# A change to a kernel

A Trainium2 kernel in Tile for eight cores. Each change is traced through the code before it is run; then its result is given, and at the end why.

## The inputs

From the reference program:

~~~python
kernel_name = 'mk_flamingo_gated_d2_seqx_r2_9564f7'
~~~

The reference program's inputs, by name, type and shape, before any split over the cores:

~~~text
x: bfloat16 [2, 1024, 512]
ctx_512: bfloat16 [2, 2048, 256]
g_xattn: bfloat16 [2]
g_ffn: bfloat16 [2]
L0_xattn_Wk: bfloat16 [512, 512]
L0_xattn_bk: bfloat16 [512]
L0_xattn_Wq: bfloat16 [512, 512]
L0_xattn_bq: bfloat16 [512]
L0_xattn_Wv: bfloat16 [512, 512]
L0_xattn_bv: bfloat16 [512]
L0_xattn_Wck: bfloat16 [256, 512]
L0_xattn_bck: bfloat16 [512]
L0_xattn_Wcq: bfloat16 [512, 512]
L0_xattn_bcq: bfloat16 [512]
L0_xattn_Wcv: bfloat16 [256, 512]
L0_xattn_bcv: bfloat16 [512]
L0_xattn_Wp: bfloat16 [512, 512]
L0_xattn_bp: bfloat16 [512]
L0_ffn_Ws: bfloat16 [512, 8]
L0_ffn_bs: bfloat16 [8]
L0_ffn_W1: bfloat16 [8, 512, 2048]
L0_ffn_b1: bfloat16 [8, 2048]
L0_ffn_W2: bfloat16 [8, 2048, 512]
L0_ffn_b2: bfloat16 [8, 512]
L1_xattn_Wq: bfloat16 [512, 512]
L1_xattn_bq: bfloat16 [512]
L1_xattn_Wk: bfloat16 [256, 512]
L1_xattn_bk: bfloat16 [512]
L1_xattn_Wv: bfloat16 [256, 512]
L1_xattn_bv: bfloat16 [512]
L1_xattn_Wo: bfloat16 [512, 512]
L1_xattn_bo: bfloat16 [512]
L1_ffn_Wr: bfloat16 [512, 8]
L1_ffn_W1: bfloat16 [8, 512, 2048]
L1_ffn_b1: bfloat16 [8, 2048]
L1_ffn_W2: bfloat16 [8, 2048, 512]
L1_ffn_b2: bfloat16 [8, 512]
~~~

## The kernel

This version passes the check below.

~~~python
import concourse.bass as bass
from concourse import mybir
from concourse.kernels.custom_comms.mesh import tile_mesh_allgather_device, tile_mesh_alltoall_device
BF = mybir.dt.bfloat16
F32 = mybir.dt.float32
I32 = mybir.dt.int32
ACTF = mybir.ActivationFunctionType
OP = mybir.AluOpType
AX = mybir.AxisListType
RG = [list(range(8))]
ALL = ("core_a", "core_b", "hbm")
HG = ("core_b", "hbm")
SCALE = 1.0 / (32.0 ** 0.5)
EPS = 1e-5
PE, ACT = mybir.EngineType.PE, mybir.EngineType.Activation
NSUB = 32
NROUND = 5
BOUND = 1e18
def input_shard_spec():
    spec = {"x": ("core_a", None, None), "ctx_512": ("core_a", None, None)}
    for n in ("Wk", "Wq", "Wv", "Wck", "Wcq", "Wcv"):
        spec["L0_xattn_" + n] = (None, HG)
    for n in ("bk", "bq", "bv", "bck", "bcq", "bcv"):
        spec["L0_xattn_" + n] = (HG,)
    for l in ("L0", "L1"):
        spec[l + "_ffn_W1"] = (ALL, None, None)
        spec[l + "_ffn_W2"] = (ALL, None, None)
        spec[l + "_ffn_b1"] = (ALL, None)
        spec[l + "_ffn_b2"] = (ALL, None)
    return spec
class K:
    pass
def kernel(tc, ins, outs):
    nc = tc.nc
    s = K()
    s.tc, s.nc, s.ins = tc, nc, ins
    order = tc.manual_schedule(engines={PE, ACT})
    with tc.sbuf_pool(name="perm", bufs=1) as perm, tc.psum_pool(name="ps", bufs=1) as ps, order:
        s.perm, s.ps, s.out = perm, ps, outs[0]
        s.res = perm.tile([128, 2, 512], F32, name="res")
        with tc.sbuf_pool(name="kv1", bufs=1) as kv1:
            s.kv1 = kv1
            s.k1T = kv1.tile([128, 4, 2048], BF, name="k1T")
            s.v1 = kv1.tile([128, 16, 512], BF, name="v1")
            s.spare = []
            with tc.sbuf_pool(name="a0", bufs=1) as a0:
                attn0(s, a0)
            with tc.sbuf_pool(name="m0", bufs=1) as m0:
                moe(s, m0, 0, 256, ACTF.Gelu_apprx_tanh)
            with tc.sbuf_pool(name="a1", bufs=1) as a1:
                attn1(s, a1)
        with tc.sbuf_pool(name="m1", bufs=1) as m1:
            moe(s, m1, 1, 512, ACTF.Gelu)
def bank(s, n):
    if n % 4 < 2:
        return psum(s, "S", [128, 2, 512], bufs=2)[:, 0, :]
    return psum(s, "YD"[n % 4 - 2], [128, 512])[:]
def idle_work(s, n, eng=None):
    for _ in range(min(n, len(s.spare))):
        s.spare.pop(0)(eng or s.nc.scalar)
def keep_warm(s, n):
    if n:
        t = psum(s, "Y", [128, 512])
    for _ in range(n):
        s.nc.tensor.matmul(t[:], lhsT=s.ones[:, 0:128], rhs=s.ones[:], start=True, stop=True)
def columns(s, t, lhsT, rhs, start, stop):
    for r in range(0, 128, 32):
        s.nc.tensor.matmul(t[r : r + 32], lhsT=lhsT[:, r : r + 32], rhs=rhs, start=start, stop=stop, tile_position=(0, r), skip_group_check=True)
def psum(s, tag, shape, dt=F32, bufs=1):
    return s.ps.tile(shape, dt, name=tag, tag=tag, bufs=bufs)
def band(s, name, dt, fill, op, keep, dims=(128,), step=1):
    nc = s.nc
    t = s.perm.tile([128, *dims], dt, name=name)
    nc.gpsimd.memset(t[:], keep)
    pat = [[step, dims[0]]] + [[0, d] for d in dims[1:]]
    nc.gpsimd.affine_select(out=t[:], in_=t[:], compare_op=op, fill=fill, base=0, pattern=pat, channel_multiplier=-1)
    return t
URGENT = ("L0_xattn_bq", "L0_xattn_bk", "L0_xattn_bcq", "L0_xattn_bck", "L0_xattn_bv", "L0_xattn_bcv")
LATER = ("L0_xattn_bp", "L1_xattn_bo", "L1_xattn_bq", "L1_xattn_bk", "L1_xattn_bv", "L0_ffn_b1", "L1_ffn_b1")
def bias_rows(s, names, eng, nm):
    rows = s.perm.tile([56, 128], BF, name="brows" + nm)
    at = {}
    r = 0
    for n in names:
        a = s.ins[n]
        a = a[0] if "b1" in n else a[:]
        c = a.shape[0] // 128
        eng.dma_start(out=rows[r : r + c, :], in_=a.rearrange("(n p) -> n p", p=128))
        at[n] = r
        r += c
    return rows, r, at
def bias_cols(s, rows, r, at, nm):
    pb = psum(s, "m", [128, 64], BF, bufs=2)
    s.nc.tensor.transpose(pb[:, 0:r], rows[0:r, :], s.ident[0:r, 0:r])
    t = s.perm.tile([128, 56], F32, name="bT" + nm)
    s.nc.vector.tensor_copy(t[:, 0:r], pb[:, 0:r])
    for n in at:
        s.bcol[n] = (t, at[n])
def consts(s):
    nc, perm = s.nc, s.perm
    s.bcol = {}
    s.ones = perm.tile([128, 512], BF, name="ones")
    nc.vector.memset(s.ones[:], 1.0)
    s.zero = perm.tile([1, 512], BF, name="zero")
    nc.vector.memset(s.zero[:], 0.0)
    s.ones_f = perm.tile([128, 128], F32, name="ones_f")
    nc.vector.memset(s.ones_f[:], 1.0)
    s.nhalf = perm.tile([128, 8], F32, name="nhalf")
    nc.vector.memset(s.nhalf[:], -0.5)
    s.dstep = perm.tile([128, NSUB - 1], F32, name="dstep")
    nc.vector.memset(s.dstep[:], -32.0)
    for lo, hi, d in ((1, 3, 2.0**-9), (3, 4, 2.0**-8), (5, 6, 2.0**-7), (9, 10, 2.0**-6), (17, 18, 2.0**-5)):
        nc.vector.memset(s.dstep[:, lo - 1 : hi - 1], -32.0 * (1.0 - d))
    s.ident = band(s, "ident", BF, 0.0, OP.is_equal, 1.0)
    s.causal = band(s, "causal", BF, 0.0, OP.is_ge, 3.0e38)
def small_loads(s):
    nc, perm, ins = s.nc, s.perm, s.ins
    s.late = bias_rows(s, LATER, nc.sync, "1")
    g = perm.tile([1, 4], BF, name="gates")
    nc.sync.dma_start(out=g[0:1, 0:2], in_=ins["g_xattn"][:].unsqueeze(0))
    nc.sync.dma_start(out=g[0:1, 2:4], in_=ins["g_ffn"][:].unsqueeze(0))
    s.g = g
    s.row = {}
    for n in ("L0_xattn_bp", "L1_xattn_bo", "L0_ffn_b2", "L1_ffn_b2", "L0_ffn_bs"):
        a = ins[n]
        d = a.shape[-1]
        t = perm.tile([1, d], BF, name="row_" + n)
        nc.sync.dma_start(out=t[:], in_=a[:] if len(a.shape) == 2 else a[:].unsqueeze(0))
        s.row[n] = t
def consts_late(s):
    nc, perm, ins = s.nc, s.perm, s.ins
    s.causalT = band(s, "causalT", BF, 3.0e38, OP.is_gt, -3.0e38)
    s.upper = band(s, "upper", BF, 0.0, OP.is_gt, 1.0)
    s.pick = band(s, "pick", BF, 0.0, OP.is_equal, 1.0, (16, 128))
    s.iota = perm.tile([128, 512], BF, name="iota")
    nc.gpsimd.iota(s.iota[:], pattern=[[1, 512]], base=-256, channel_multiplier=0, allow_small_or_imprecise_dtypes=True)
    s.kidx = perm.tile([128, 4], F32, name="kidx")
    nc.gpsimd.iota(s.kidx[:], pattern=[[128, 4]], base=-256, channel_multiplier=1, allow_small_or_imprecise_dtypes=True)
    s.cidx = perm.tile([128, NSUB - 1, 16], BF, name="cidx")
    nc.gpsimd.iota(s.cidx[:], pattern=[[1, NSUB - 1], [0, 16]], base=1, channel_multiplier=0, allow_small_or_imprecise_dtypes=True)
def gates_row(s):
    s.gt = s.perm.tile([1, 4], F32, name="gt")
    s.nc.scalar.activation(s.gt[:], s.g[:], ACTF.Tanh)
def gates(s):
    nc, perm = s.nc, s.perm
    pg = psum(s, "m", [128, 4], F32, bufs=2)
    nc.tensor.matmul(pg[:], lhsT=s.ones_f[0:1, :], rhs=s.gt[:], start=True, stop=True)
    s.gate = perm.tile([128, 4], F32, name="gate")
    nc.vector.tensor_copy(s.gate[:], pg[:])
def bias(s, n, i=0):
    t, c = s.bcol[n]
    return t[:, c + i : c + i + 1]
def load_w(s, pool, n, kc, m, eng=None, tag=None):
    t = pool.tile([128, kc, m], BF, name="w_" + n, tag=tag or "w_" + n)
    a = s.ins[n]
    a = a[0] if len(a.shape) == 3 else a[:]
    (eng or s.nc.sync).dma_start(out=t[:], in_=a.rearrange("(c p) m -> p c m", p=128))
    return t
def ln_coef(s, pool, x, n, nm):
    nc = s.nc
    st = pool.tile([128, n, 6], F32, name="st" + nm)
    mv = pool.tile([128, n, 2], F32, name="mv" + nm)
    ve = pool.tile([128, n], F32, name="ve" + nm)
    rs = pool.tile([128, n], F32, name="rs" + nm)
    for i in range(n):
        nc.vector.bn_stats(st[:, i, :], x[:, i, :])
    for i in range(n):
        nc.vector.bn_aggr(mv[:, i, :], st[:, i, :])
    nc.vector.tensor_scalar_add(ve[:], mv[:, :, 1], EPS)
    nc.gpsimd.tensor_tensor(rs[:], ve[:], s.nhalf[:, 0:n], OP.pow)
    return mv, rs
def ln_stat(s, pool, i, nm):
    if i == 0:
        s.st = pool.tile([128, 2, 6], F32, name="st" + nm)
        s.mv = pool.tile([128, 2, 2], F32, name="mv" + nm)
        s.ve = pool.tile([128, 2], F32, name="ve" + nm)
        s.rs = pool.tile([128, 2], F32, name="rs" + nm)
    s.nc.vector.bn_stats(s.st[:, i, :], s.res[:, i, :])
    s.nc.vector.bn_aggr(s.mv[:, i, :], s.st[:, i, :])
    s.nc.vector.tensor_scalar_add(s.ve[:, i : i + 1], s.mv[:, i, 1:2], EPS)
    s.nc.gpsimd.tensor_tensor(s.rs[:, i : i + 1], s.ve[:, i : i + 1], s.nhalf[:, 0:1], OP.pow)
def router_weights(s, l, pool):
    nc = s.nc
    w, bn, ws = ((s.wp, "L0_xattn_bp", s.ws[0]), (s.wo1, "L1_xattn_bo", s.ws[1]))[l]
    wT = s.kv1.tile([128, 4, 512], BF, name=f"wT{l}", tag="wT")
    hl = s.perm.tile([128, 2, 4, 8], BF, name=f"hl{l}")
    k = s.perm.tile([128, 24], F32, name=f"rk{l}")
    s.router[l] = (hl, k)
    bb = pool.tile([128, 4, 128], BF, name=f"bb{l}")
    def turn(jp):
        t = psum(s, "m", [128, 2, 512], BF, bufs=2)
        for jj in range(2):
            for c in range(4):
                nc.tensor.transpose(t[:, jj, 128 * c : 128 * c + 128], w[:, c, 256 * jp + 128 * jj : 256 * jp + 128 * jj + 128], s.ident[:])
        (nc.scalar.copy if l else nc.vector.tensor_copy)(wT[:, 2 * jp : 2 * jp + 2, :], t[:])
        if jp == 0:
            bt, bc = s.bcol[bn]
            nc.vector.tensor_copy(bb[:], bt[:, bc : bc + 4].unsqueeze(2).broadcast_to([128, 4, 128]))
    def mult():
        t = psum(s, "m", [128, 64], bufs=2)
        for c in range(4):
            for j in range(4):
                nc.tensor.matmul(t[:, 8 * c : 8 * c + 8], lhsT=wT[:, j, 128 * c : 128 * c + 128], rhs=ws[:, j, :], start=j == 0, stop=j == 3)
        for j in range(4):
            nc.tensor.matmul(t[:, 32:40], lhsT=s.ones[:, 0:128], rhs=ws[:, j, :], start=j == 0, stop=j == 3)
        for j in range(4):
            nc.tensor.matmul(t[:, 40:48], lhsT=bb[:, j, :], rhs=ws[:, j, :], start=j == 0, stop=j == 3)
        nc.tensor.matmul(t[:, 48:56], lhsT=s.ones[0:1, 0:128], rhs=s.row["L0_ffn_bs"][:], start=True, stop=True)
        nc.vector.tensor_copy(k[:], t[:, 32:56])
        hi = hl[:, 0, :, :].rearrange("p c e -> p (c e)")
        nc.vector.tensor_copy(hi, t[:, 0:32])
        nc.vector.tensor_tensor(hl[:, 1, :, :].rearrange("p c e -> p (c e)"), t[:, 0:32], hi, OP.subtract)
    return [lambda: turn(0), lambda: turn(1), mult]
def router_old(s, l, pool, parts):
    nc = s.nc
    xT = [pool.tile([128, 4, 256], BF, name=f"roT{l}{u}") for u in range(len(parts))]
    def turn(u):
        t = psum(s, "m", [128, 4, 256], BF, bufs=2)
        for i in range(2):
            for c in range(4):
                nc.tensor.transpose(t[:, c, 128 * i : 128 * i + 128], parts[u][:, i, 128 * c : 128 * c + 128], s.ident[:])
        nc.vector.tensor_copy(xT[u][:], t[:])
    def mult():
        t = psum(s, "m", [128, 2, 8], bufs=2)
        n = 4 * len(parts)
        for i in range(2):
            for q in range(n):
                nc.tensor.matmul(t[:, i, :], lhsT=xT[q // 4][:, q % 4, 128 * i : 128 * i + 128], rhs=s.ws[l][:, q % 4, :], start=q == 0, stop=q == n - 1)
        s.old = s.perm.tile([128, 2, 8], F32, name=f"old{l}")
        k = s.router[l][1]
        nc.vector.scalar_tensor_tensor(s.old[:], k[:, 8:16].unsqueeze(1).broadcast_to([128, 2, 8]), s.gate[:, l : l + 1], t[:], OP.mult, OP.add)
    return [lambda u=u: turn(u) for u in range(len(parts))] + [mult]
def router_raw(s, l, yT):
    nc = s.nc
    hl = s.router[l][0]
    t = psum(s, "m", [128, 2, 8], bufs=2)
    for i in range(2):
        for q in range(8):
            nc.tensor.matmul(t[:, i, :], lhsT=yT[:, q % 4, 128 * i : 128 * i + 128], rhs=hl[:, q // 4, q % 4, :], start=q == 0, stop=q == 7)
    s.raw = s.perm.tile([128, 2, 8], F32, name="raw")
    nc.vector.scalar_tensor_tensor(s.raw[:], t[:], s.gate[:, l : l + 1], s.old[:], OP.mult, OP.add)
def inverse(s, pool, d, nm, chk, then=None):
    nc = s.nc
    dT = pool.tile([128, 16, 32], F32, name="dT" + nm)
    nc.vector.transpose(dT[:].rearrange("p a b -> p (a b)"), d)
    r = pool.tile([128, 16], F32, name="rT" + nm)
    nc.vector.reciprocal(r[:], dT[:, :, 0])
    jk = pool.tile([128, 16], F32, name="jk" + nm)
    nc.vector.scalar_tensor_tensor(jk[:], dT[:, :, 0], 1.0, r[:], OP.mult, OP.max, accum_out=chk)
    if then is not None:
        then()
    rb = pool.tile([128, 16, 32], F32, name="rB" + nm)
    nc.vector.tensor_copy(rb[:], r[:].unsqueeze(2).broadcast_to([128, 16, 32]))
    rc = pool.tile([128, 512], F32, name="rc" + nm)
    nc.vector.transpose(rc[:], rb[:].rearrange("p a b -> p (a b)"))
    return rc
def guard_flag(s, P, chk, n):
    nc = s.nc
    jk = P.tile([128, n], F32, name="okj")
    ok = P.tile([128, 1], F32, name="ok")
    nc.vector.tensor_scalar(jk[:], chk[:], BOUND, 0.0, OP.is_le, OP.add, accum_out=ok[:])
    t = psum(s, "m", [128, 8], bufs=2)
    nc.tensor.matmul(t[0:1, 0:1], lhsT=ok[:], rhs=s.ones_f[:, 0:1], start=True, stop=True)
    flag = P.tile([1, 1], I32, name="flag")
    nc.vector.tensor_scalar(flag[:], t[0:1, 0:1], 128.0 * n - 0.5, None, OP.is_lt)
    return flag
def guard(s, flag, body):
    idle_work(s, 2)
    keep_warm(s, 2 if s.spare else 0)
    v = s.nc.values_load(flag[0:1, 0:1])
    with s.tc.If(v > 0, preferred_fallthrough_block=False):
        with s.tc.sbuf_pool(name="ex", bufs=1) as X:
            body(X)
def exact(s, P, srcs, outs, bcol):
    nc = s.nc
    hm = P.tile([128, 4], F32, name="xhm")
    hn = P.tile([128, 4], F32, name="xhn")
    nc.vector.memset(hm[:], 0.0)
    for h in range(4):
        nc.vector.memset(hm[32 * h : 32 * h + 32, h : h + 1], 1.0)
    nc.vector.tensor_scalar(hn[:], hm[:], -1.0, 1.0, OP.mult, OP.add)
    tbl = P.tile([128, 17], BF, name="xtbl")
    nc.vector.memset(tbl[:, 0:8], 3.0e38)
    nc.vector.memset(tbl[:, 8:17], -3.0e38)
    with s.tc.For_i(0, 32) as u:
        h, blk = u % 4, u // 4
        hs = P.tile([128, 2], F32, name="xhs")
        nc.vector.tensor_copy(hs[:, 0:1], hm[:, bass.ds(h, 1)])
        nc.vector.tensor_copy(hs[:, 1:2], hn[:, bass.ds(h, 1)])
        bt = P.tile([128, 1], F32, name="xbt")
        nc.vector.tensor_copy(bt[:], bcol(blk))
        yq = P.tile([128, 128], F32, name="xyq")
        for n, (qq, kk, vv, keys, diag) in enumerate(srcs):
            qm = P.tile([128, 128], BF, name="xqm")
            nc.vector.tensor_scalar(qm[:], qq[:, bass.ds(blk * 128, 128)], hs[:, 0:1], None, OP.mult)
            kk, vv = kk(blk), vv(blk)
            if diag:
                hl = P.tile([128, 2, 8], BF, name="xhl")
                nc.vector.tensor_copy(hl[:, 0, :], tbl[:, bass.ds(7 - blk, 8)])
                nc.vector.tensor_copy(hl[:, 1, :], tbl[:, bass.ds(8 - blk, 8)])
                mask = P.tile([128, 8, 128], BF, name="xmask")
                nc.vector.tensor_tensor(mask[:], s.causalT[:].unsqueeze(1).broadcast_to([128, 8, 128]), hl[:, 0, :].unsqueeze(2).broadcast_to([128, 8, 128]), OP.min)
                nc.vector.tensor_tensor(mask[:], mask[:], hl[:, 1, :].unsqueeze(2).broadcast_to([128, 8, 128]), OP.max)
            mx = P.tile([128, 2], F32, name="xmx")
            S = []
            for c in range(keys // 1024):
                t = psum(s, "S", [128, 2, 512], bufs=2)
                for b in range(2):
                    nc.tensor.matmul(t[:, b, :], lhsT=qm[:], rhs=kk[:, 1024 * c + 512 * b : 1024 * c + 512 * b + 512], start=True, stop=True)
                t = t[:].rearrange("p a b -> p (a b)")
                if diag:
                    nc.vector.tensor_tensor(t, t, mask[:].rearrange("p a b -> p (a b)"), OP.min)
                nc.vector.tensor_reduce(mx[:, c : c + 1], t, AX.X, OP.max)
                S.append(t)
            nm = P.tile([128, 1], F32, name="xnm")
            nc.vector.tensor_reduce(nm[:], mx[:, 0 : len(S)], AX.X, OP.max)
            nc.vector.tensor_scalar(nm[:], nm[:], -SCALE, None, OP.mult)
            p = P.tile([128, 2048], BF, name="xp")
            sm = P.tile([128, 2], F32, name="xsm")
            for c, t in enumerate(S):
                nc.scalar.activation(p[:, 1024 * c : 1024 * c + 1024], t, ACTF.Exp, scale=SCALE, bias=nm[:], accum_out=sm[:, c : c + 1])
            ri = P.tile([128, 1], F32, name="xri")
            nc.vector.tensor_reduce(ri[:], sm[:, 0 : len(S)], AX.X, OP.add)
            nc.vector.reciprocal(ri[:], ri[:])
            pT = P.tile([128, 8, 128], BF, name="xpT")
            y = psum(s, "Y", [128, 512])
            nt = keys // 128
            for k0 in range(0, nt, 8):
                t = psum(s, "m", [128, 8, 128], BF, bufs=2)
                for j in range(8):
                    nc.tensor.transpose(t[:, j, :], p[:, 128 * (k0 + j) : 128 * (k0 + j) + 128], s.ident[:])
                nc.vector.tensor_copy(pT[:], t[:])
                for j in range(8):
                    nc.tensor.matmul(y[:, 0:128], lhsT=pT[:, j, :], rhs=vv[:, k0 + j, :], start=k0 + j == 0, stop=k0 + j == nt - 1)
            if n == 0:
                nc.vector.tensor_scalar(yq[:], y[:, 0:128], ri[:], None, OP.mult)
            else:
                nc.vector.scalar_tensor_tensor(yq[:], y[:, 0:128], ri[:], yq[:], OP.mult, OP.add)
        yb = P.tile([128, 128], BF, name="xyb")
        nc.vector.tensor_copy(yb[:], yq[:])
        t = psum(s, "m", [128, 128], BF, bufs=2)
        nc.tensor.transpose(t[:], yb[:], s.ident[:])
        mine = P.tile([128, 128], F32, name="xyq")
        nc.vector.tensor_scalar(mine[:], t[:], bt[:], hs[:, 0:1], OP.add, OP.mult)
        for o, base in outs:
            old = P.tile([128, 128], F32, name="xold")
            nc.vector.tensor_scalar(old[:], o[:, bass.ds(blk * 128 + base, 128)], hs[:, 1:2], None, OP.mult)
            nc.vector.tensor_tensor(o[:, bass.ds(blk * 128 + base, 128)], old[:], mine[:], OP.add)
def attn0(s, P):
    nc, tc, ins = s.nc, s.tc, s.ins
    x = P.tile([128, 8, 512], BF, name="x")
    xr = ins["x"][0].rearrange("(n p) d -> p n d", p=128)
    ctx = P.tile([128, 16, 256], BF, name="ctx", tag="ctx")
    cr = ins["ctx_512"][0].rearrange("(n p) d -> p n d", p=128)
    def lx(h):
        nc.sync.dma_start(out=x[:, 2 * h : 2 * h + 2, :], in_=xr[:, 2 * h : 2 * h + 2, :])
    def lc(h):
        nc.sync.dma_start(out=ctx[:, 8 * h : 8 * h + 8, :], in_=cr[:, 8 * h : 8 * h + 8, :])
    lx(0)
    lx(1)
    lc(0)
    wck = load_w(s, P, "L0_xattn_Wck", 2, 128)
    wcv = load_w(s, P, "L0_xattn_Wcv", 2, 128)
    wcq = load_w(s, P, "L0_xattn_Wcq", 4, 128)
    lc(1)
    urgent = bias_rows(s, URGENT, nc.scalar, "0")
    consts(s)
    warm = P.tile([128, 8], F32, name="warm")
    nc.scalar.activation(warm[:], s.nhalf[:], ACTF.Exp)
    keep_warm(s, 16)
    wk = load_w(s, P, "L0_xattn_Wk", 4, 128)
    wq = load_w(s, P, "L0_xattn_Wq", 4, 128)
    wv = load_w(s, P, "L0_xattn_Wv", 4, 128)
    lx(2)
    lx(3)
    s.wk1 = load_w(s, s.kv1, "L1_xattn_Wk", 2, 512)
    s.wv1 = load_w(s, s.kv1, "L1_xattn_Wv", 2, 512)
    s.wp = load_w(s, s.perm, "L0_xattn_Wp", 4, 512)
    s.wq1 = load_w(s, s.perm, "L1_xattn_Wq", 4, 512)
    s.wo1 = load_w(s, s.perm, "L1_xattn_Wo", 4, 512)
    s.ws = [load_w(s, s.perm, "L0_ffn_Ws", 4, 8), load_w(s, s.perm, "L1_ffn_Wr", 4, 8)]
    small_loads(s)
    load_ffn(s, 0)
    xnT = P.tile([128, 4, 1024], BF, name="xnT")
    qT = P.tile([128, 1024], BF, name="qT")
    kT = P.tile([128, 1024], BF, name="kT")
    cqT = P.tile([128, 1024], BF, name="cqT")
    v = P.tile([128, 8, 128], BF, name="v")
    ctxT = s.ctxT = s.kv1.tile([128, 2, 2048], BF, name="ctxT")
    kcT = P.tile([128, 2048], BF, name="kcT")
    vc = P.tile([128, 16, 128], BF, name="vc")
    xns = {}
    def norm(h):
        xn = xns[h] = P.tile([128, 4, 512], BF, name="xn", tag="xn")
        for u in range(2):
            n0 = 4 * h + 2 * u
            mv, rs = ln_coef(s, P, x[:, n0 : n0 + 2, :], 2, f"a{h}{u}")
            for i in range(2):
                nc.vector.tensor_scalar(xn[:, 2 * u + i, :], x[:, n0 + i, :], mv[:, i, 0:1], rs[:, i : i + 1], OP.subtract, OP.mult)
    def xT(h, cp):
        t = psum(s, "m", [128, 2, 512], BF, bufs=2)
        for i in range(4):
            for cc in range(2):
                c = 2 * cp + cc
                nc.tensor.transpose(t[:, cc, 128 * i : 128 * i + 128], xns[h][:, i, 128 * c : 128 * c + 128], s.ident[:])
        if cp and h == 0:
            nc.vector.tensor_copy(xnT[:, 2, 0:512], t[:, 0, :])
            nc.scalar.copy(xnT[:, 3, 0:512], t[:, 1, :])
        else:
            nc.vector.tensor_copy(xnT[:, 2 * cp : 2 * cp + 2, 512 * h : 512 * h + 512], t[:])
    def halves(mult, done):
        t = []
        def first():
            t.append(psum(s, "m", [128, 512], bufs=2))
            mult(t[0], 0)
        def second():
            mult(t[0], 1)
            done(t[0])
        return [first, second]
    def proj(h, w, b, dst, eng="v"):
        def mult(t, u):
            for c in (2 * u, 2 * u + 1):
                columns(s, t, w[:, c, :], xnT[:, c, 512 * h : 512 * h + 512], c == 0, c == 3)
        def done(t):
            nc.vector.tensor_scalar_add(dst[:, 512 * h : 512 * h + 512], t[:], bias(s, b))
        return halves(mult, done)
    def projv(h):
        def mult(t, u):
            for i in (2 * u, 2 * u + 1):
                for c in range(4):
                    columns(s, t[:, 128 * i : 128 * i + 128], xnT[:, c, 512 * h + 128 * i : 512 * h + 128 * i + 128], wv[:, c, :], c == 0, c == 3)
        def done(t):
            nc.vector.tensor_copy(v[:, 4 * h : 4 * h + 4, :].rearrange("p i d -> p (i d)"), t[:])
        return halves(mult, done)
    def cT(g):
        t = psum(s, "m", [128, 2, 512], BF, bufs=2)
        for c in range(2):
            for i in range(4):
                nc.tensor.transpose(t[:, c, 128 * i : 128 * i + 128], ctx[:, 4 * g + i, 128 * c : 128 * c + 128], s.ident[:])
        (nc.scalar.copy if g < 1 else nc.vector.tensor_copy)(ctxT[:, :, 512 * g : 512 * g + 512], t[:])
    def ck(g):
        t = psum(s, "m", [128, 512], bufs=2)
        for c in range(2):
            columns(s, t, wck[:, c, :], ctxT[:, c, 512 * g : 512 * g + 512], c == 0, c == 1)
        if g < 1:
            nc.scalar.activation(kcT[:, 512 * g : 512 * g + 512], t[:], ACTF.Identity, bias=bias(s, "L0_xattn_bck"))
        else:
            nc.vector.tensor_scalar_add(kcT[:, 512 * g : 512 * g + 512], t[:], bias(s, "L0_xattn_bck"))
    def cv(g):
        t = psum(s, "m", [128, 4, 128], bufs=2)
        for i in range(4):
            for c in range(2):
                columns(s, t[:, i, :], ctxT[:, c, 512 * g + 128 * i : 512 * g + 128 * i + 128], wcv[:, c, :], c == 0, c == 1)
        (nc.scalar.copy if g < 1 else nc.vector.tensor_copy)(vc[:, 4 * g : 4 * g + 4, :], t[:])
    pid = nc.vector.partition_id()
    xo = P.tile([128, 2, 512], BF, name="xo")
    s.router = {}
    Q = ("L0_xattn_bq", qT)
    KK = ("L0_xattn_bk", kT)
    CQ = ("L0_xattn_bcq", cqT)
    norm(0)
    consts_late(s)
    cT(0)
    bias_cols(s, *urgent, "0")
    ck(0)
    xT(0, 0)
    xT(0, 1)
    for f in proj(0, wcq, *CQ):
        f()
    cv(0)
    def own_tokens():
        nc.vector.tensor_copy(xo[:], x[:, bass.ds((pid % 4) * 2, 2), :])
        nc.gpsimd.tensor_copy(s.res[:], xo[:])
    w0 = router_weights(s, 0, P)
    fill = []
    def more(n, fs):
        fill.extend([("", f) for f in fs[:-1]] + [(n, fs[-1])])
    for g in (1, 2, 3):
        more(f"ck{g}", [lambda g=g: cT(g), lambda g=g: ck(g)])
        more(f"cv{g}", [lambda g=g: cv(g)])
        if g == 2:
            more("n1", [lambda: norm(1)])
    more("", [lambda: xT(1, 0), lambda: xT(1, 1)])
    more("cq1", proj(1, wcq, *CQ))
    more("k0", proj(0, wk, *KK))
    more("q0", proj(0, wq, *Q))
    more("v0", projv(0))
    more("k1", proj(1, wk, *KK))
    more("q1", proj(1, wq, *Q))
    more("v1", projv(1))
    more("", [lambda: (own_tokens(), bias_cols(s, *s.late, "1"), gates_row(s))] + w0[0:2] + [lambda: gates(s), w0[2]] + router_old(s, 0, P, [xo]))
    s.spare = kv1_pieces(s)
    for _ in range(5):
        more("", [lambda p=s.spare.pop(0): [f() for f in p("m", nc.vector)]])
    done = {"cq0"}
    done |= {"ck0", "cv0"}
    def pop():
        if fill:
            n, f = fill.pop(0)
            f()
            done.add(n)
    def need(n):
        while n not in done:
            pop()
    bvs = P.tile([128, 1], F32, name="bvs")
    nc.vector.tensor_add(bvs[:], bias(s, "L0_xattn_bv"), bias(s, "L0_xattn_bcv"))
    ydup = P.tile([128, 8, 256], BF, name="ydup", tag="xn")
    chk = P.tile([128, 4], F32, name="chk")
    ysb = P.tile([128, 2, 512], F32, name="ysb")
    steps = []
    for qc, kind in ((0, 1), (1, 1), (0, 0), (1, 0)):
        n = 16 if kind else 4 * qc + 4
        for kt in range(n):
            off = 0 if kind else max(0, kt * 128 - qc * 512)
            for hp in range(2):
                steps.append((qc, kind, kt, hp, off, kt == 0, kt == n - 1))
    pairs = len(steps) // 2
    acc = {}
    def last_sums():
        w = [(lambda eng, f=f: f()) for f in router_weights(s, 1, s.kv1)]
        kv = [(lambda eng, f=f: [g() for g in f("S", eng)]) for f in s.spare]
        s.spare = w[0:2] + kv[0:4] + w[2:3] + kv[4:]
        idle_work(s, 4)
        s.flag = guard_flag(s, P, chk, 4)
    def finish_job(qc, kind):
        y, d = acc.pop((qc, kind))
        c = 2 * qc + kind
        yc = P.tile([128, 512], F32, name="yc")
        e = nc.vector if c == 2 else nc.gpsimd
        (nc.scalar.copy if c == 2 else nc.vector.tensor_copy)(yc[:], y[:])
        rc = inverse(s, P, d[:], "0", chk[:, c : c + 1], last_sums if c == 2 else None)
        if kind:
            e.tensor_tensor(ysb[:, qc, :], yc[:], rc[:], OP.mult)
            e.tensor_tensor(ysb[:, qc, :], ysb[:, qc, :], bvs[:].broadcast_to([128, 512]), OP.add)
        else:
            e.tensor_tensor(yc[:], yc[:], rc[:], OP.mult)
            o = [ydup[:, u + 2 * qc : u + 2 * qc + 2, :].rearrange("p j t -> p (j t)") for u in (0, 4)]
            e.tensor_tensor(o[0], yc[:], ysb[:, qc, :], OP.add)
            e.tensor_copy(o[1], o[0])
    keep_warm(s, 5)
    with tc.sbuf_pool(name="pp", bufs=6) as PP:
        live = {}
        def score(i):
            qc, kind, kt, hp, off, first, last = steps[i]
            if kind == 0:
                need("k%d" % qc)
                need("q%d" % qc)
                kk, qq = kT, qT
            else:
                need("cq%d" % qc)
                need("ck%d" % (kt // 4))
                kk, qq = kcT, cqT
            S = psum(s, "S", [128, 2, 512], bufs=2)
            p = PP.tile([128, 2, 512], BF, name="p")
            for hh in range(2):
                r = 32 * (2 * hp + hh)
                nc.tensor.matmul(S[:, hh, off:512], lhsT=kk[r : r + 32, 128 * kt : 128 * kt + 128],
                                 rhs=qq[r : r + 32, 512 * qc + off : 512 * qc + 512], start=True, stop=True, tile_position=(r, 0))
            nc.scalar.activation(p[:, :, off:512], S[:, :, off:512], ACTF.Exp, scale=SCALE)
            if kind == 0 and 128 * kt >= 512 * qc:
                nc.vector.tensor_tensor(p[:, :, off : off + 128], p[:, :, off : off + 128],
                                        s.causal[:].unsqueeze(1).broadcast_to([128, 2, 128]), OP.min)
            live[i] = p
        def values(j):
            qc, kind, kt, _, off, first, last = steps[2 * j]
            if kind == 0:
                need("v%d" % qc)
                vv = v
            else:
                need("cv%d" % (kt // 4))
                vv = vc
            if (qc, kind) not in acc:
                acc[qc, kind] = (psum(s, "Y", [128, 512]), psum(s, "D", [128, 512]))
            y, d = acc[qc, kind]
            ph = [live[2 * j], live[2 * j + 1]]
            for h in range(4):
                r = 32 * h
                nc.tensor.matmul(y[r : r + 32, off:512], lhsT=vv[:, kt, r : r + 32], rhs=ph[h // 2][:, h % 2, off:512], start=first, stop=last, tile_position=(0, r))
            for h in range(4):
                r = 32 * h
                nc.tensor.matmul(d[r : r + 32, off:512], lhsT=s.ones[:, 0:32], rhs=ph[h // 2][:, h % 2, off:512], start=first, stop=last, tile_position=(0, r))
            if last:
                finish_job(qc, kind)
        for j in range(pairs + 1):
            if j < pairs:
                score(2 * j)
                score(2 * j + 1)
            if j:
                values(j - 1)
            if j < pairs and not steps[2 * j][4]:
                pop()
        while fill:
            pop()
    def redo(X):
        yflat = ydup[:].rearrange("p j t -> p (j t)")
        exact(s, X, [(qT, lambda b: kT, lambda b: v, 1024, True), (cqT, lambda b: kcT, lambda b: vc, 2048, False)],
              [(yflat, 0), (yflat, 1024)], lambda b: bvs[:])
    guard(s, s.flag, redo)
    recv = P.tile([128, 8, 256], BF, name="yrecv", tag="ctx")
    tile_mesh_alltoall_device(tc, recv[:], ydup[:], replica_groups=RG)
    own = P.tile([128, 4, 256], BF, name="yown")
    idle_work(s, 4)
    nc.vector.tensor_copy(own[:], recv[:, bass.ds((pid // 4) * 4, 4), :])
    proj_res(s, own, s.wp, "L0_xattn_bp", 0)
def proj_res(s, yT, w, b, l):
    nc = s.nc
    for i in range(2):
        t = psum(s, "m", [128, 512], bufs=2)
        nc.tensor.matmul(t[:], lhsT=s.ones[0:1, 0:128], rhs=s.row[b][:], start=True, stop=False)
        for c in range(4):
            nc.tensor.matmul(t[:], lhsT=yT[:, c, 128 * i : 128 * i + 128], rhs=w[:, c, :], start=False, stop=c == 3)
        nc.vector.scalar_tensor_tensor(s.res[:, i, :], t[:], s.gate[:, l : l + 1], s.res[:, i, :], OP.mult, OP.add)
        ln_stat(s, s.perm, i, f"m{l}")
    router_raw(s, l, yT)
    if l == 0:
        idle_work(s, 4)
    keep_warm(s, 12 if l else 4)
def load_ffn(s, l, after=None):
    s.ffn = []
    for n, kc, m in (("W1", 4, 2048), ("W2", 16, 512)):
        t = s.perm.tile([128, kc, m], BF, name=f"w_L{l}_{n}", tag="ffn" + n)
        if after is not None:
            s.nc.vector.tensor_copy(t[0:1, 0, 0:1], after)
        s.nc.sync.dma_start(out=t[:], in_=s.ins[f"L{l}_ffn_{n}"][0].rearrange("(c p) m -> p c m", p=128))
        s.ffn.append(t)
def moe(s, P, l, k, gelu):
    nc, tc = s.nc, s.tc
    res = s.res
    nk = k // 128
    mv, rs = s.mv, s.rs
    rk = s.router[l][1]
    ng = P.tile([128, 2, 8], F32, name="ng")
    nl = P.tile([128, 2, 8], F32, name="nl")
    for i in range(2):
        nc.vector.scalar_tensor_tensor(ng[:, i, :], rk[:, 0:8], mv[:, i, 0:1], s.raw[:, i, :], OP.mult, OP.subtract)
    for i in range(2):
        if l == 0:
            nc.vector.scalar_tensor_tensor(nl[:, i, :], ng[:, i, :], rs[:, i : i + 1], rk[:, 16:24], OP.mult, OP.subtract)
        else:
            nc.vector.tensor_scalar(nl[:, i, :], ng[:, i, :], rs[:, i : i + 1], None, OP.mult)
    mn = P.tile([128, 2], F32, name="mn")
    nc.vector.tensor_reduce(mn[:], nl[:], AX.X, OP.min)
    le = P.tile([128, 2, 8], F32, name="le")
    sm = P.tile([128, 2], F32, name="sm")
    for i in range(2):
        nc.scalar.activation(le[:, i, :], nl[:, i, :], ACTF.Exp, scale=-1.0, bias=mn[:, i : i + 1], accum_out=sm[:, i : i + 1])
    dummy = P.tile([128, 8], F32, name="dummy")
    nc.vector.reciprocal(sm[:], sm[:])
    pr = P.tile([128, 8, 2], F32, name="pr")
    nc.vector.tensor_tensor(pr[:].rearrange("p e i -> p i e"), le[:], sm[:].unsqueeze(2).broadcast_to([128, 2, 8]), OP.mult)
    pv = P.tile([128, 8, 2], F32, name="pv")
    tile_mesh_alltoall_device(tc, pv[:], pr[:], replica_groups=RG)
    xb = P.tile([128, 2, 512], BF, name="xb")
    nb = P.tile([128, 2], F32, name="nb")
    nc.gpsimd.tensor_tensor(nb[:], mv[:, :, 0], rs[:], OP.mult)
    nc.gpsimd.tensor_scalar(nb[:], nb[:], -1.0, None, OP.mult)
    for i in range(2):
        nc.scalar.activation(xb[:, i, :], res[:, i, :], ACTF.Identity, bias=nb[:, i : i + 1], scale=rs[:, i : i + 1])
    xall = P.tile([128, 8, 1024], BF, name="xall")
    tile_mesh_allgather_device(tc, xall[:], xb[:].rearrange("p i d -> p (i d)"), "R p f -> S p R f", replica_groups=RG)
    pv2 = pv[:].rearrange("p r i -> p (r i)")
    idle_work(s, 4)
    pbc, parts = spread(s, P, "p", pr[:].rearrange("p e i -> p (e i)"), nc.scalar.copy)
    nt = NSUB - 1
    w = P.tile([128, 16], F32, name="w0")
    ub = P.tile([128, 16], BF, name="ub0")
    nc.vector.tensor_scalar(ub[:], pv2, float(NSUB), None, OP.mult)
    nc.vector.tensor_scalar(w[:], pv2, float(NSUB), None, OP.mult)
    for rnd in range(NROUND):
        ge = P.tile([128, nt, 16], BF, name="ge", bufs=2)
        nc.vector.tensor_tensor(ge[:], ub[:].unsqueeze(1).broadcast_to([128, nt, 16]), s.cidx[:], OP.is_ge)
        cnt = psum(s, "m", [128, nt], bufs=2)
        for j in range(16):
            nc.tensor.matmul(cnt[:], lhsT=s.ones[:, 0:128], rhs=ge[:, :, j], start=j == 0, stop=j == 15)
        parts.pop(0)()
        idle_work(s, 1)
        keep_warm(s, 2 * l)
        if rnd == 3:
            nc.scalar.activation(dummy[:], le[:, 0, :], gelu)
        w32 = P.tile([128, 16], F32, name="w32", bufs=2)
        nc.vector.tensor_scalar(w32[:], w[:], float(NSUB), None, OP.mult)
        num = P.tile([128, 1], F32, name="num", bufs=2)
        jk = P.tile([128, nt], F32, name="jkc", bufs=2)
        nc.vector.scalar_tensor_tensor(jk[:], cnt[:], float(k), s.dstep[:], OP.is_ge, OP.mult, accum_out=num[:])
        if rnd < NROUND - 1:
            ub = P.tile([128, 16], BF, name="ub", bufs=2)
            nc.vector.tensor_scalar(ub[:], w32[:], num[:], None, OP.add)
        w = P.tile([128, 16], F32, name="w", bufs=2)
        nc.vector.tensor_scalar(w[:], w32[:], num[:], None, OP.add)
    sel = P.tile([128, 16], BF, name="sel")
    nc.vector.tensor_scalar(sel[:], w[:], 0.0, None, OP.is_ge)
    cum = P.tile([128, 16], F32, name="cum")
    nc.vector.tensor_tensor_scan(cum[:], s.ones_f[:, 0:16], sel[:], 0.0, OP.mult, OP.add)
    exc = P.tile([128, 16], BF, name="exc")
    nc.vector.tensor_tensor(exc[:], cum[:], sel[:], OP.subtract)
    if l:
        pw = psum(s, "m", [128, 16], bufs=2)
        nc.tensor.matmul(pw[:], lhsT=s.ones[:, 0:128], rhs=exc[:], start=True, stop=True)
        wi = P.tile([1, 16], I32, name="wi")
        nc.vector.tensor_scalar(wi[:], pw[0:1, :], float(k - 128), None, OP.min)
    pp = psum(s, "m", [128, 16], bufs=2)
    nc.tensor.matmul(pp[:], lhsT=s.upper[:], rhs=sel[:], start=True, stop=False)
    nc.tensor.matmul(pp[:], lhsT=s.ones[:, 0:128], rhs=exc[:], start=False, stop=True)
    far = P.tile([128, 16], F32, name="far")
    nc.vector.tensor_scalar(far[:], sel[:], -8192.0, 8192.0 - 256.0, OP.mult, OP.add)
    ni = 4 if l else 2
    pos = P.tile([128, 8, ni], F32, name="pos")
    pos2 = P.tile([128, 16], F32, name="pos2")
    nc.vector.tensor_tensor(pos2[:], pp[:], far[:], OP.add)
    nc.gpsimd.tensor_copy(pos[:, :, 0:2], pos2[:].rearrange("p (r i) -> p r i", i=2))
    if l:
        nc.scalar.copy(pos[:, :, 2:4], pw[:].rearrange("p (r i) -> p r i", i=2))
    posw = P.tile([128, 8, ni], F32, name="posw")
    tile_mesh_alltoall_device(tc, posw[:], pos[:], replica_groups=RG)
    if l:
        kt0 = P.tile([128, 8, 2], F32, name="kt0")
        nc.vector.tensor_scalar(kt0[:], posw[:, :, 2:4], 128.0, None, OP.is_ge)
        nc.vector.scalar_tensor_tensor(kt0[:], posw[:, :, 2:4], 256.0, kt0[:], OP.is_ge, OP.add)
        slot = P.tile([128, 8, 2], F32, name="slot")
        nc.vector.scalar_tensor_tensor(slot[:], kt0[:], -128.0, posw[:, :, 0:2], OP.mult, OP.add)
        ri = P.tile([1, 16], I32, name="ri")
        nc.vector.tensor_scalar(ri[:], kt0[0:1].rearrange("p r i -> p (r i)"), 2048.0, None, OP.mult)
        posw = slot
    posw2 = posw[:].rearrange("p r i -> p (r i)")
    n = 128 if l else k
    oh = P.tile([128, 16, n], BF, name="oh")
    at = pos2[:]
    if l:
        rel = P.tile([128, 16], F32, name="rel")
        nc.vector.tensor_scalar(rel[:], pw[:], float(k - 128), None, OP.min)
        nc.vector.tensor_tensor(rel[:], pos2[:], rel[:], OP.subtract)
        at = rel[:]
    for t in range(16):
        nc.vector.tensor_scalar(oh[:, t, :], s.iota[:, 0:n], at[:, t : t + 1], None, OP.is_equal)
    g = [bank(s, c) for c in range(4)]
    where = [slice(0, k)] * 16
    if l:
        for c in range(4):
            nc.tensor.matmul(g[c][:, 0:k], lhsT=s.ones[0:1, 0:128], rhs=s.zero[:], start=True, stop=False, skip_group_check=True)
        _, v = nc.values_load_multi_w_load_instructions(wi[0:1, :], engines=(PE,), min_val=0, max_val=k - 128,
                                                        skip_runtime_bounds_check_because="a prefix count, cut at the maximum")
        where = [bass.ds(v[t], 128) for t in range(16)]
    for cs in ((0,), (1,), (2,), (3,)) if l else ((0, 1), (2, 3)):
        for t in range(16):
            for c in cs:
                nc.tensor.matmul(g[c][:, where[t]], lhsT=xall[:, t // 2, 512 * (t % 2) + 128 * c : 512 * (t % 2) + 128 * c + 128],
                                 rhs=oh[:, t, :], start=l == 0 and t == 0, stop=t == 15, skip_group_check=l == 1)
    xsT = P.tile([128, 4, k], BF, name="xsT")
    for c in range(4):
        (nc.scalar.copy if c % 2 else nc.vector.tensor_copy)(xsT[:, c, :], g[c][:, 0:k])
    w1, w2 = s.ffn
    hT = P.tile([128, 16, k], BF, name="hT")
    cw = P.tile([128, 2, 2048], BF, name="cw")
    for f in range(16):
        t = bank(s, f)[:, 0:k]
        for c in range(4):
            nc.tensor.matmul(t, lhsT=w1[:, c, 128 * f : 128 * f + 128], rhs=xsT[:, c, :], start=c == 0, stop=c == 3)
        nc.scalar.activation(hT[:, f, :], t, gelu, bias=bias(s, f"L{l}_ffn_b1", f))
        if f == 1:
            posb, parts = spread(s, P, "q", posw2, nc.vector.tensor_copy)
        if f % 2 and parts:
            parts.pop(0)()
        if f == 11:
            for kt in range(2):
                nc.vector.scalar_tensor_tensor(cw[:, kt, :], posb[:], s.kidx[:, kt : kt + 1], pbc[:], OP.is_equal, OP.mult)
    gate = s.gate[:, 2 + l : 3 + l]
    b2 = s.row[f"L{l}_ffn_b2"]
    def second(kt, t, c0, c1):
        nc.tensor.matmul(t, lhsT=s.ones[0:1, 0:128], rhs=b2[:, c0:c1], start=True, stop=False)
        for f in range(16):
            nc.tensor.matmul(t, lhsT=hT[:, f, 128 * kt : 128 * kt + 128], rhs=w2[:, f, c0:c1], start=False, stop=f == 15)
    def send(dst, t, nm, stream):
        eo = P.tile([128, t.shape[-1]], BF, name="eo" + nm, bufs=2)
        nc.scalar.copy(eo[:], t)
        tile_mesh_allgather_device(tc, dst, eo[:], "R p f -> S p R f", replica_groups=RG, stream=stream)
    if l == 0:
        rcv = [P.tile([128, 8, 512], BF, name=f"rcv{kt}") for kt in range(2)]
        for kt in range(2):
            t = psum(s, "YD"[kt], [128, 512])
            second(kt, t[:], 0, 512)
            send(rcv[kt][:], t[:], "", "ab"[kt])
        nc.scalar.activation(dummy[:], hT[:, 15, 0:8], ACTF.Exp)
        acc = [bank(s, 2 * i) for i in range(2)]
        for kt in range(2):
            for i in range(2):
                for e in range(8):
                    nc.tensor.matmul(acc[i], lhsT=cw[:, kt, 256 * e + 128 * i : 256 * e + 128 * i + 128], rhs=rcv[kt][:, e, :],
                                     start=kt == 0 and e == 0, stop=kt == 1 and e == 7)
        for i in range(2):
            nc.vector.scalar_tensor_tensor(res[:, i, :], acc[i], gate, res[:, i, :], OP.mult, OP.add)
            ln_stat(s, s.perm, i, "b")
        return
    rcv = [P.tile([128, 4, 8, 256], BF, name=f"rcv{h}") for h in range(2)]
    for kt in range(4):
        if kt == 2:
            _, first = nc.values_load_multi_w_load_instructions(ri[0:1, :], engines=(PE,), min_val=0, max_val=4096,
                                                                skip_runtime_bounds_check_because="one of 0, 2048 and 4096")
        if kt < 3:
            t = psum(s, "D" if kt % 2 else "Y", [128, 512])
            second(kt, t[:], 0, 512)
            for h in range(2):
                send(rcv[h][:, kt], t[:, 256 * h : 256 * h + 256], f"{h}", "ab"[h])
        else:
            for h in range(2):
                t = psum(s, "m", [128, 256], bufs=2)
                second(kt, t[:], 256 * h, 256 * h + 256)
                send(rcv[h][:, kt], t[:], f"{h}", "ab"[h])
    for h in range(2):
        flat = rcv[h][:].rearrange("p k e d -> p (k e d)")
        for i in range(2):
            acc = bank(s, 2 * h + i)[:, 0:256]
            for w in range(2):
                for e in range(8):
                    nc.tensor.matmul(acc, lhsT=cw[:, w, 256 * e + 128 * i : 256 * e + 128 * i + 128],
                                     rhs=flat[:, bass.ds(first[2 * e + i] + (2048 * w + 256 * e), 256)], start=w == 0 and e == 0, stop=w == 1 and e == 7)
            fin = P.tile([128, 256], BF, name=f"fin{i}{h}")
            nc.vector.scalar_tensor_tensor(fin[:], acc, gate, res[:, i, 256 * h : 256 * h + 256], OP.mult, OP.add)
            every = P.tile([128, 8, 256], BF, name=f"every{i}{h}")
            tile_mesh_allgather_device(tc, every[:], fin[:], "R p f -> S p R f", replica_groups=RG, stream="ab"[i])
            for b in range(2):
                o = s.out[b].rearrange("(r i p) d -> i p r d", i=2, p=128)[i]
                nc.sync.dma_start(out=o[:, :, 256 * h : 256 * h + 256], in_=every[:, 4 * b : 4 * b + 4, :])
def spread(s, P, nm, col, copy):
    nc = s.nc
    cb = P.tile([128, 16], BF, name="cb" + nm)
    rT = P.tile([16, 128], BF, name="rT" + nm)
    dst = P.tile([128, 2048], BF, name="bc" + nm)
    def turn():
        copy(cb[:], col)
        t = psum(s, "m", [128, 128], BF, bufs=2)
        nc.tensor.transpose(t[0:16, :], cb[:], s.ident[:])
        copy(rT[:], t[0:16, :])
    def part(u):
        t = psum(s, "m", [128, 512], bufs=2)
        for j in range(4):
            nc.tensor.matmul(t[:, 128 * j : 128 * j + 128], lhsT=s.pick[0:16, 4 * u + j, :], rhs=rT[:], start=True, stop=True)
        copy(dst[:, 512 * u : 512 * u + 512], t[:])
    return dst, [turn] + [lambda u=u: part(u) for u in range(4)]
def kv1_pieces(s):
    nc = s.nc
    def split(tag, eng, mult, out, b):
        t = []
        def mm(t, lhsT, rhs, c):
            if tag == "m":
                columns(s, t, lhsT, rhs, c == 0, c == 1)
            else:
                nc.tensor.matmul(t, lhsT=lhsT, rhs=rhs, start=c == 0, stop=c == 1)
        def first():
            t.append(psum(s, tag, [128, 2, 512] if tag == "S" else [128, 512], bufs=2))
            t[0] = t[0][:, 0, :] if tag == "S" else t[0][:]
            mult(t[0], 0, mm)
        def second():
            mult(t[0], 1, mm)
            if eng is nc.scalar:
                nc.scalar.activation(out, t[0], ACTF.Identity, bias=b()) if b else nc.scalar.copy(out, t[0])
            elif b:
                nc.vector.tensor_scalar_add(out, t[0], b())
            else:
                nc.vector.tensor_copy(out, t[0])
        return [first, second]
    def key(m, g):
        def mult(t, c, mm):
            mm(t, s.wk1[:, c, 128 * m : 128 * m + 128], s.ctxT[:, c, 512 * g : 512 * g + 512], c)
        return lambda tag, eng: split(tag, eng, mult, s.k1T[:, m, 512 * g : 512 * g + 512], lambda: bias(s, "L1_xattn_bk", m))
    def val(i):
        def mult(t, c, mm):
            mm(t, s.ctxT[:, c, 128 * i : 128 * i + 128], s.wv1[:, c, :], c)
        return lambda tag, eng: split(tag, eng, mult, s.v1[:, i, :], None)
    return [key(m, g) for g in range(4) for m in range(4)] + [val(i) for i in range(16)]
def attn1(s, P):
    nc, tc = s.nc, s.tc
    res = s.res
    load_ffn(s, 1, s.res[0:1, 1, 0:1])
    mv, rs = s.mv, s.rs
    xb = P.tile([128, 2, 512], BF, name="xb1")
    xT = P.tile([128, 4, 256], BF, name="xT1")
    qT = P.tile([128, 4, 256], BF, name="q1T")
    hi = P.tile([128, 2, 512], BF, name="hi")
    lo = P.tile([128, 2, 512], BF, name="lo")
    yT = P.tile([128, 4, 256], BF, name="y1T")
    chk = P.tile([128, 2], F32, name="chk1")
    live = {}
    steps = [(mp, kt, rp) for mp in range(2) for kt in range(16) for rp in range(2)]
    acc = {}
    for i in range(2):
        nc.vector.tensor_scalar(xb[:, i, :], res[:, i, :], mv[:, i, 0:1], rs[:, i : i + 1], OP.subtract, OP.mult)
    with tc.sbuf_pool(name="pp1", bufs=9) as PP:
        def query(m):
            t = psum(s, "m", [128, 256], bufs=2)
            for c in range(4):
                columns(s, t, s.wq1[:, c, 128 * m : 128 * m + 128], xT[:, c, :], c == 0, c == 3)
            nc.vector.tensor_scalar_add(qT[:, m, :], t[:], bias(s, "L1_xattn_bq", m))
        def score(i):
            mp, kt, rp = steps[i]
            if i % 3 < 2:
                S = psum(s, "S", [128, 2, 2, 256], bufs=2)
                S = [S[:, rr] for rr in range(2)], S
            else:
                S = [psum(s, "m", [128, 2, 256], bufs=2)[:] for _ in range(2)], None
            p = PP.tile([128, 2, 2, 256], BF, name="p1")
            for mm in range(2):
                for rr in range(2):
                    r = 32 * (2 * rp + rr)
                    m = 2 * mp + mm
                    nc.tensor.matmul(S[0][rr][:, mm, :], lhsT=s.k1T[r : r + 32, m, 128 * kt : 128 * kt + 128], rhs=qT[r : r + 32, m, :],
                                     start=True, stop=True, tile_position=(r, 0))
            live[i] = p, S
        def expo(i):
            p, (parts, whole) = live[i]
            if whole is not None:
                nc.scalar.activation(p[:], whole[:], ACTF.Exp, scale=SCALE)
            else:
                for rr in range(2):
                    nc.scalar.activation(p[:, rr], parts[rr], ACTF.Exp, scale=SCALE)
        def values(j):
            mp, kt, _ = steps[2 * j]
            first, last = kt == 0, kt == 15
            if first:
                acc[mp] = psum(s, "Y", [128, 2, 256]), psum(s, "D", [128, 2, 256])
            y, d = acc[mp]
            for heads in (0,), (1, 2, 3):
                for mm in range(2):
                    m = 2 * mp + mm
                    for h in heads:
                        r = 32 * h
                        nc.tensor.matmul(y[r : r + 32, mm, :], lhsT=s.v1[:, kt, 128 * m + r : 128 * m + r + 32], rhs=live[2 * j + h // 2][0][:, h % 2, mm, :],
                                         start=first and mm == 0, stop=last, tile_position=(0, r), skip_group_check=True)
            for h in range(4):
                r = 32 * h
                nc.tensor.matmul(d[r : r + 32, :, :], lhsT=s.ones[:, 0:32], rhs=live[2 * j + h // 2][0][:, h % 2, :, :], start=first, stop=last, tile_position=(0, r))
        def last_sums():
            keep_warm(s, 5)
            s.flag = guard_flag(s, P, chk, 2)
        def finish(mp):
            y, d = acc[mp]
            yf = P.tile([128, 2, 256], F32, name="yf1", bufs=2)
            (nc.scalar.copy if mp else nc.vector.tensor_copy)(yf[:], y[:])
            rc = inverse(s, P, d[:].rearrange("p a b -> p (a b)"), "1", chk[:, mp : mp + 1], last_sums if mp else None)
            nc.vector.tensor_tensor(yf[:].rearrange("p a b -> p (a b)"), yf[:].rearrange("p a b -> p (a b)"), rc[:], OP.mult)
            for mm in range(2):
                m = 2 * mp + mm
                nc.vector.tensor_scalar_add(yT[:, m, :], yf[:, mm, :], bias(s, "L1_xattn_bv", m))
        idle_work(s, len(s.spare))
        for i in range(2):
            t = psum(s, "m", [128, 4, 128], BF, bufs=2)
            for c in range(4):
                nc.tensor.transpose(t[:, c, :], xb[:, i, 128 * c : 128 * c + 128], s.ident[:])
            (nc.scalar.copy if i else nc.vector.tensor_copy)(xT[:, :, 128 * i : 128 * i + 128], t[:])
        nc.scalar.copy(hi[:], res[:])
        nc.gpsimd.tensor_tensor(lo[:], res[:], hi[:], OP.subtract)
        query(0)
        query(1)
        score(0)
        score(1)
        expo(0)
        expo(1)
        fill = [lambda: query(2), lambda: query(3)] + router_old(s, 1, P, [hi, lo])
        n = len(steps) // 2
        for j in range(1, n + 2):
            if j < n:
                for i in (2 * j, 2 * j + 1):
                    score(i)
                for i in (2 * j, 2 * j + 1):
                    expo(i)
            if j >= 2:
                values(j - 2)
                if fill and j % 3 == 0:
                    fill.pop(0)()
                if j - 2 == n // 2 - 1:
                    finish(0)
        finish(1)
        keep_warm(s, 6)
    def redo(X):
        def keys(b):
            t = X.tile([128, 2048], BF, name="xk")
            nc.vector.tensor_copy(t[:], s.k1T[:].rearrange("p m t -> p (m t)")[:, bass.ds((b // 2) * 2048, 2048)])
            return t
        def vals(b):
            t = X.tile([128, 16, 128], BF, name="xv")
            nc.vector.tensor_copy(t[:], s.v1[:, :, bass.ds((b // 2) * 128, 128)])
            return t
        bt, bc = s.bcol["L1_xattn_bv"]
        exact(s, X, [(qT[:].rearrange("p m t -> p (m t)"), keys, vals, 2048, False)], [(yT[:].rearrange("p m t -> p (m t)"), 0)],
              lambda b: bt[:, bass.ds(b // 2 + bc, 1)])
    guard(s, s.flag, redo)
    proj_res(s, yT, s.wo1, "L1_xattn_bo", 1)
~~~

## The check

Each version is built for the chip and then run in the instruction-level simulator with its race detector on. The run must end, and the outputs must be finite and agree with the reference within bounds. A version can fail by a data race, a semaphore race, a deadlock, NaN or inf, wrong values, a read of memory that it has not written, or a refusal by the build. The simulator fills memory that was never written with NaN and refuses most reads of bytes that still belong to an earlier tile. Tile gives a tile its slot at its first write; tiles of one tag take their slots in the order in which the code first writes them, while other ready work may be reordered; a deadlock over slots is found when the kernel is built.

## Change 1, to the kernel above

~~~diff
--- before.py
+++ after.py
@@ -471,7 +471,7 @@
     def own_tokens():
         nc.vector.tensor_copy(xo[:], x[:, bass.ds((pid % 4) * 2, 2), :])
         nc.gpsimd.tensor_copy(s.res[:], xo[:])
-    w0 = router_weights(s, 0, P)
+    w0, old = router_weights(s, 0, P), router_old(s, 0, P, [xo])
     fill = []
     def more(n, fs):
         fill.extend([("", f) for f in fs[:-1]] + [(n, fs[-1])])
@@ -488,9 +488,9 @@
     more("k1", proj(1, wk, *KK))
     more("q1", proj(1, wq, *Q))
     more("v1", projv(1))
-    more("", [lambda: (own_tokens(), bias_cols(s, *s.late, "1"), gates_row(s))] + w0[0:2] + [lambda: gates(s), w0[2]] + router_old(s, 0, P, [xo]))
+    more("", [lambda: (own_tokens(), bias_cols(s, *s.late, "1"), gates_row(s))] + w0[0:2] + [lambda: gates(s)] + old[0:1])
     s.spare = kv1_pieces(s)
-    for _ in range(5):
+    for _ in range(7):
         more("", [lambda p=s.spare.pop(0): [f() for f in p("m", nc.vector)]])
     done = {"cq0"}
     done |= {"ck0", "cv0"}
@@ -519,7 +519,7 @@
     def last_sums():
         w = [(lambda eng, f=f: f()) for f in router_weights(s, 1, s.kv1)]
         kv = [(lambda eng, f=f: [g() for g in f("S", eng)]) for f in s.spare]
-        s.spare = w[0:2] + kv[0:4] + w[2:3] + kv[4:]
+        s.spare = kv[0:6] + [lambda eng, f=f: f() for f in (w0[2], old[1])] + w + kv[6:]
         idle_work(s, 4)
         s.flag = guard_flag(s, P, chk, 4)
     def finish_job(qc, kind):
@@ -599,7 +599,7 @@
     recv = P.tile([128, 8, 256], BF, name="yrecv", tag="ctx")
     tile_mesh_alltoall_device(tc, recv[:], ydup[:], replica_groups=RG)
     own = P.tile([128, 4, 256], BF, name="yown")
-    idle_work(s, 4)
+    idle_work(s, 7)
     nc.vector.tensor_copy(own[:], recv[:, bass.ds((pid // 4) * 4, 4), :])
     proj_res(s, own, s.wp, "L0_xattn_bp", 0)
 def proj_res(s, yT, w, b, l):
~~~

### Trace

1. The hunks in order.
- Hunk 1: `router_old(s, 0, P, [xo])` is now built beside `router_weights(s, 0, P)`, naming `old`.
- Hunk 2: the fill tail loses `w0[2]` and `old[1]`, keeping `w0[0:2]`, `gates` and `old[0:1]`; the loop takes 7 pieces from `s.spare` instead of 5, on PSUM tag "m".
- Hunk 3: `s.spare` becomes `kv[0:6]`, then `w0[2]`, `old[1]`, then the layer-1 router work `w`, then `kv[6:]`. Shared SBUF tag "wT" (bufs=1) is touched.
- Hunk 4: `idle_work(s, 4)` after the all-to-all becomes `idle_work(s, 7)`.

2. Hunk 1, construction time. `router_old` creates only `roT00` at the call; `s.router[l][1]`, `s.gate` and `s.ws` are read inside the closures. `xo` and `s.router = {}` stand above the line. The moved call therefore reads nothing early.

3. Hunk 2, fill count. Before: 10 items for ck/cv/n1, 2 xT, 14 projection halves, 7 router items, 5 pieces, 38 in all. After: 26 + 5 + 7 = 38. Pops with `off == 0`: 32 cross steps, 1 for qc 0 (kt 0), 5 for qc 1 (kt 0 to 4), again 38, besides those forced by `need`. The fill is thus empty by the last `values`. The final `while fill` stands behind it in any case.

4. The two extra pieces are `key(1,1)` and `key(2,1)`, covering columns 512 to 1023. They read `ctxT` from `cT(1)`, run long before, and `L1_xattn_bk` from `bias_cols(s, *s.late, "1")`, the first item of that tail. `columns` writes four 32-row quadrants of one "m" bank, with start at c 0 and stop at c 1. By the Trainium skill's PSUM page the clearing is per bank and quadrant, so the four groups do not disturb each other.

5. Hunk 3, the list. 32 − 7 = 25 pieces remain; with 2 + 3 others the list holds 30. `[lambda eng, f=f: f() for f in ...]` binds f by default argument, so each lambda calls its own function. The call passes `eng`, which is accepted.

6. When does each item run? `last_sums` takes 4: kv 0 to 3. `guard` takes 2: kv 4 and 5, before the `If`. `idle_work(s, 7)` takes `w0[2]`, `old[1]`, `w[0]`, `w[1]`, `w[2]`, kv 6 and kv 7. Then `proj_res` takes 4, `moe` 4 and its rounds 5; 26 are used, and attn1's `idle_work(s, len(s.spare))` runs the last 4. All 32 key and value pieces are issued before attn1's first score.

7. Are the values of `w0[2]` ready and in time? It reads `wT0` from both turns, `bb0` from `turn(0)`, and `s.row["L0_ffn_bs"]`; the turns ran in the fill. It writes `rk0` and `hl0`. Next `old[1]` reads `roT00` (from `old[0]`, after `own_tokens` filled `xo`), `rk0`, and `s.gate` (from the fill). It sets `s.old`. `proj_res`, which calls `router_raw(s, 0, ...)`, comes after these, so `hl0`, `s.gate` and `s.old` are written first. `w[2]` does not set `s.old`. The pool `a0` holding `bb0` and `roT00` is still open.

8. Does `wT1` take the slot of `wT0` too early? `wT1` is created in `last_sums`, while `wT0` still awaits its reader. The slot is given at first write, however, which is the scalar copy in `w[0]`, issued after `w0[2]`. On PE the order is `w0[2]` matmuls, `old[1]` matmuls, `w[0]` transposes; the scalar copy waits for the release, whose last reader lies ahead. No cycle arises. Had `w` kept its old front place, the copy would have waited on a later matmul; the list puts it behind.

9. PSUM tag "m", bufs=2, across the seven items: `w0[2]` takes one slot and is emptied by vector copies; `old[1]` takes the other and is emptied by a vector op needing `rk0`, written by those copies; `w[0]` reuses the first after its copies. Each release depends only on earlier work. The vector copy `own` waits on the all-to-all, but is written after these and none of them needs it. kv 6 and 7 use "S", whose earlier users have finished their scalar readers.

10. Space: no tile is added or enlarged, only lifetimes move within bufs=1 tags. Operands, engines and memories are those of the same functions. The `If` body reads `qT`, `kT`, `cqT` and the values, none of which moved.

11. Weighing: the riskiest new access is the late read of `wT0` against the write of `wT1` in one slot; it is closed by `(w0[2], old[1])] + w`, which keeps the reader first on PE. No step found a fault, so the forecast is that the version passes.

Verdict before the run: it passes the check (chance of passing: 92 in 100).

### Result

The version passed the check.

## Why change 1 passed

A near version deadlocked:

~~~text
concourse.bass_interp.DeadlockException: Deadlock detected!
Tile wT1_1795 (needed by I-1808, InstTensorCopy from kernel.py::195) is waiting for a slot of tag 'wT' of pool 'kv1' (bufs=1); all of that tag's slots are held by wT0_367.
Tile m_1831 (needed by I-1832, InstMatmult from kernel.py::263) is waiting for a slot of tag 'm' (without tag= or offset=, a tile's tag is its name) of pool 'ps' (bufs=2); all of that tag's slots are held by m_1799, m_1810.
If the tiles on a line above must be live at the same time, raise bufs= for their tag or give some of them another tag.
[cut]
~~~

From that version to this one:

~~~diff
--- before.py
+++ after.py
@@ -520,5 +520,5 @@
         w = [(lambda eng, f=f: f()) for f in router_weights(s, 1, s.kv1)]
         kv = [(lambda eng, f=f: [g() for g in f("S", eng)]) for f in s.spare]
-        s.spare = w[0:2] + kv[0:4] + [lambda eng, f=f: f() for f in (w0[2], old[1])] + w[2:3] + kv[4:]
+        s.spare = kv[0:6] + [lambda eng, f=f: f() for f in (w0[2], old[1])] + w + kv[6:]
         idle_work(s, 4)
         s.flag = guard_flag(s, P, chk, 4)
@@ -600,5 +600,5 @@
     tile_mesh_alltoall_device(tc, recv[:], ydup[:], replica_groups=RG)
     own = P.tile([128, 4, 256], BF, name="yown")
-    idle_work(s, 6)
+    idle_work(s, 7)
     nc.vector.tensor_copy(own[:], recv[:, bass.ds((pid // 4) * 4, 4), :])
     proj_res(s, own, s.wp, "L0_xattn_bp", 0)
~~~

The most fragile place is tag "wT" of pool `kv1`, with one slot: `wT0` is last read by the matmuls of `w0[2]`, and `wT1` is first written by the copy in `w[0]`. The change moves `w0[2]` out of the fill, which had run it before `last_sums`, into the spare list that also holds `w`. What keeps it right is `kv[0:6] + [... (w0[2], old[1])] + w`: the last reader of `wT0` precedes, in PE order, every piece that needs the slot.

The near version put `w[0:2]` first. There `idle_work(s, 4)` ran both turns, and the message has `wT1_1795` waiting because `wT0_367` holds the slot. The turns' transposes filled `m_1799` and `m_1810`, which their blocked copies could not drain. The next "m" user, I-1832 (likely the `guard_flag` matmul), then waited for a slot; PE is scheduled manually, so `w0[2]`, written later, could not overtake it.

The rule, from the message and the code: a tile takes its slot at first write, so in a bufs=1 tag the holder's last reader must not stand, on an in-order engine, behind work that the waiter holds up. In the passing version `guard_flag` finds "m" free, since the only spare-list pieces run before it are `kv[0:4]`, on tag "S".

On a chip. No chip run of this version is shown, and a pass in the simulator leaves that open.

The trace in hindsight. The forecast was right. Step 8 decided it: it named `wT0` against `wT1` and predicted the old front place would make the copy wait on a later matmul, which the near version's run confirms. It did not follow the second half, where the two undrained "m" tiles stop PE.

Step 9, "is emptied by vector copies", is false: `mult` also drains its tile with a `tensor_tensor` subtract. Step 10, "only lifetimes move within bufs=1 tags", is false: two key pieces move from PSUM tag "S" to "m", both bufs=2. Its next sentence, that operands, engines and memories stay the same, is false for these two pieces as well: `p("m", nc.vector)` drains them on the Vector engine, where `idle_work` had used `nc.scalar`, and their matmuls now go through `columns`. The counts 38, 30 and 26 hold on recount. No step rested on left-out lines. The pass bears out step 7, that `s.old` and `hl0` are ready for `router_raw`.

To carry over. When work is deferred into a queue that also holds the next user of a bufs=1 tag, check that the old tile's last reader is queued before the new tile's first write, and that blocked copies do not hold all PSUM slots that instructions ahead of that reader need.
